# A change to a kernel

A Trainium2 kernel in raw Bass. Each change is traced through the code before it is run; then its result is given, and at the end why.

## The inputs

From the reference program:

~~~python
kernel_name = 'mk_gnn_preln_d2_gnn_r8_99d4df'
~~~

The reference program's inputs, by name, type and shape:

~~~text
x: float32 [6250, 256]
src: int32 [206250]
dst: int32 [206250]
edge_type_8: int32 [206250]
L0_gnn_weight: float32 [8, 256, 256]
L0_gnn_bias: float32 [256]
L1_gnn_W: float32 [256, 256]
L1_gnn_b: float32 [256]
~~~

## The kernel

This version passes the check below. Parts that the changes do not touch are left out, as marked.

~~~python
import concourse.bass as bass
from concourse import mybir
from contextlib import ExitStack
P = 128
LOT = 3
WIN = 16
HALF = 64
LOTS = 11
SUB = 8
SPAN = 4
PAIR = 2
PAD_DST = 30000.0
PAD_NEXT = 31000.0
FAR = 64.0
GROUP = 4
EARLY_GROUPS = 6
STAGED_GROUPS = 3
FIRST_BATCHES = 3
MOVE_SLOTS = 5
BATCH = 5
BATCHES = (5, 5, 5, 5, 5, 5, 5, 3, 2, 2, 2, 2, 1, 1, 2)
HALVES = 2
RING0 = 7
HOTS = 5
AHEAD = 4
LOT_BANKS = 2
LOTS_PER_BANK = 2
NHOT = 8
WRAP = 3
COUNT_BANK = 2
NCOUNT = 3
IOTA_BANK = 5
LEAD = 3
PARTS = ((0, 8), (1, 7), (2, 6), (3, 4, 5))
SEAM = 5
PACE = 3.85
FIRST_WIN = 13
NOUT = 4
LATE_TILE = 30
WIDE = 8
WIDEN_AHEAD = 2
class Dims:
    def __init__(self, n, e, d, rel):
        self.n, self.e, self.d, self.rel = n, e, d, rel
        self.nb = d // P
        self.cps = LOT * LOTS
        self.chunks = -(-e // P)
        self.segs = -(-self.chunks // self.cps)
        self.tiles = -(-(n + HALF) // P)
        self.kt = -(-(self.segs + 1) * LOTS // P)
        self.ncol = self.kt * P * LOT
# ... lines 52 to 55 left out
        self.groups = -(-self.tiles // GROUP)
        self.batches = len(BATCHES)
        ends = [sum(BATCHES[:b + 1]) for b in range(self.batches)]
        assert ends[-1] == self.tiles
        self.batch = [(e - m, e) for e, m in zip(ends, BATCHES)]
        self.group = [(GROUP * g, min(GROUP * (g + 1), self.tiles)) for g in range(self.groups)]
        self.last_rows = n - (P * (self.tiles - 1) - HALF)
def ahead(value):
    return not isinstance(value, int) or value > 0
def program(nc, x, src, dst, etype, w0, b0, w1, b1, out):
    f32, bf16, i32, i16 = mybir.dt.float32, mybir.dt.bfloat16, mybir.dt.int32, mybir.dt.int16
    ALU, ACT, AX = mybir.AluOpType, mybir.ActivationFunctionType, mybir.AxisListType
    D = Dims(x.shape[0], src.shape[0], x.shape[1], w0.shape[0])
    N, E, DF, R, NB, KT, T = D.n, D.e, D.d, D.rel, D.nb, D.kt, D.tiles
    DF3 = 3 * DF
    LIM = 2 * P - WIN
    table0 = nc.dram_tensor("table0", (T * P, DF), f32).ap()
    table1 = nc.dram_tensor("table1", (T * P, 2 * DF), f32).ap()
    table1_any = nc.dram_tensor("table1_any", (T * P, DF3), bf16).ap()
    x1_d = nc.dram_tensor("x1_d", (T * P, DF), f32).ap()
    ends_d = nc.dram_tensor("ends_d", (2, D.ncol + SPAN), f32).ap()
    records = nc.dram_tensor("records", (D.ncol * P + (SPAN + 1) * P, 2), i16).ap()
    offs_d = nc.dram_tensor("offs_d", (KT, P), i32).ap()
    whole = ExitStack()
    with whole:
        def sb(name, shape, dt, ctx=whole):
            return ctx.enter_context(nc.sbuf_tensor(name, shape, dt))
        def sem(name, ctx=whole):
            return ctx.enter_context(nc.semaphore(name))
# ... lines 85 to 89 left out
        LE = LOT * P
# ... lines 91 to 100 left out
        ps_slot = whole.enter_context(nc.psum_tensor("ps_slot", [P, 6, 512], f32))
        ps_proj = whole.enter_context(nc.psum_tensor("ps_proj", [P, 512], f32))
        ps_aux = whole.enter_context(nc.psum_tensor("ps_aux", [P, 512], f32))
        with ExitStack() as pro:
# ... lines 105 to 108 left out
            S = {k: sem("p_" + k) for k in names}
            BT = 5
            XL = [(a, min(a + BT, T)) for a in range(0, T, BT)]
            NX = len(XL)
            s_t0 = sem("p_t0")
            s_x = [sem(f"p_x_{i}") for i in range(len(XL))]
            er = [sb(f"er{i}", [P, KT, LE], i32, pro) for i in range(4)]
            rec = sb("rec", [P, KT, LE, 2], i16, pro)
# ... lines 117 to 121 left out
            KC = KT * LOT
# ... lines 123 to 148 left out
            FULLT = (N - HALF) // P
# ... lines 150 to 163 left out
                def compare_ends():
                    eng.wait_ge(S["ends"], 1)
                    eng.wait_ge(S["padf"], 1)
                    eng.dma_start(ends_d[:, D.ncol:D.ncol + SPAN], padf[:, :]).then_inc(S["endw"], 16)
                    for i in range(2):
                        eng.dma_start(ends_d[i, 0:D.ncol].rearrange("(k p q) -> p k q", p=P, q=LOT),
                                      ends[:, i, :].rearrange("p (k q) -> p k q", q=LOT)).then_inc(S["endw"], 16)
                    eng.wait_ge(S["endw"], 48)
                    for i, (r, o) in enumerate(((1, 0), (0, 1))):
                        eng.dma_start(near[:, i, :], ends_d[r, o:o + D.ncol].rearrange("(p c) -> p c", p=P)).then_inc(S["near"], 16)
                def window_starts():
                    eng.wait_ge(S["rel"], 1)
                    eng.dma_start(offs_d, relT[:, :]).then_inc(S["offw"], 16)
                    eng.wait_ge(S["offw"], 16)
                    row = offs_d.rearrange("(o k) p -> o (k p)", o=1)[:, 0:D.segs * LOTS].rearrange("o (s j) -> o s j", j=LOTS)
                    eng.dma_start(offr[:, :, 0:LOTS], row).then_inc(S["offrd"], 16)
# ... lines 180 to 206 left out
                def store_records():
                    eng.wait_ge(S["rec"], 2)
                    eng.dma_start(records[0:D.ncol * P, :].rearrange("(k p j) q -> p k (j q)", p=P, j=LE),
                                  rec[:, :, :, :].rearrange("p k j q -> p k (j q)")).then_inc(S["recw"], 16)
                    eng.dma_start(records[D.ncol * P:(D.ncol + SPAN + 1) * P, :].rearrange("(c e) q -> c (e q)", c=SPAN + 1), padr[:, :]).then_inc(S["recw"], 16)
                def root(li):
                    a, b = XL[li]
                    eng.wait_ge(S["agg"], li + 1)
                    eng.activation(rs[:, a:b], mv[:, a:b, 1], ACT.Sqrt, bias=eps[:, :]).then_inc(S["sd"], 1)
                def first(li):
                    eng.wait_ge(S["nbias"], li + 1)
                    a, b = XL[li]
                    for t in range(a, b):
                        last = eng.activation(xres[:, t, :], xres[:, t, :], ACT.Relu, scale=rs[:, t:t + 1], bias=nb[:, t:t + 1])
                    last.then_inc(S["h32"], 1)
                def copy_weights(r):
                    eng.wait_ge(S["wtp"], r + 1)
                    eng.activation(w0t[:, r, :, :].rearrange("p b o -> p (b o)"), ps_slot[:, (n_edge + r) % 6, 0:NB * DF], ACT.Copy).then_inc(S["wcp"], 1)
                def copy_keys(i):
                    eng.wait_ge(S["etp"], i + 1)
                    dest = (idxT[:, :], keyT[:, :])[i // KT]
                    k = i % KT
                    m = min(P, D.cols // LOT - k * P)
                    eng.activation(dest[:, k * LE:k * LE + m * LOT].rearrange("p (l q) -> p q l", q=LOT),
                                   ps_slot[:, i % 6, 0:LE].rearrange("p (q l) -> p q l", q=LOT)[:, :, 0:m], ACT.Copy).then_inc(S["acp"], 1)
# ... lines 232 to 287 left out
            def _(eng):
                seg_f, base, rel, orig = (small[:, i, :] for i in range(4))
                ne = [0]
                def step(ins):
                    ne[0] += 1
                    ins.then_inc(S["epse"], 1)
                    if ahead(ne[0]):
                        eng.wait_ge(S["epse"], ne[0])
# ... lines 296 to 308 left out
                def edge_offsets():
                    step(eng.tensor_reduce(base, ends[:, 0, :].rearrange("p (k q) -> p k q", q=LOT), AX.X, ALU.min))
                    step(eng.tensor_tensor(rel, base, orig, ALU.subtract))
                    step(eng.tensor_scalar(rel, rel, 0.0, float(LIM), ALU.max, ALU.min))
                    step(eng.tensor_tensor(base, rel, orig, ALU.add))
                def edge_keys():
                    bc = small[:, 1, :].unsqueeze(2).to_broadcast([P, KT, LE])
                    step(eng.tensor_tensor(ef[2][:, :, :], ef[3][:, :, :], bc, ALU.subtract))
                    step(eng.scalar_tensor_tensor(ef[1][:, :, :], er[2][:, :, :], float(WIN), ef[2][:, :, :], ALU.mult, ALU.add))
                def edge_sources():
                    eng.tensor_scalar(ef[0][:, :, :], er[1][:, :, :], float(HALF), None, ALU.add).then_inc(S["edge"], 1)
                def stats(li):
                    a, b = XL[li]
                    n_x = (a == 0) + (min(b, FULLT + 1) > max(a, 1)) + (b == T)
                    eng.wait_ge(s_x[li], 16 * n_x)
                    for t in range(a, b):
                        last = eng.bn_stats(st6[:, t, :], xres[:, t, :])
                    last.then_inc(S["stat"], 1)
                    eng.wait_ge(S["stat"], li + 1)
                    for t in range(a, b):
                        last = eng.bn_aggr(mv[:, t, :], st6[:, t, :])
                    last.then_inc(S["agg"], 1)
                def scales(li):
                    a, b = XL[li]
                    eng.wait_ge(S["sd"], li + 1)
                    eng.reciprocal(rs[:, a:b], rs[:, a:b]).then_inc(S["rstd"], 1)
                    eng.wait_ge(S["rstd"], li + 1)
                    eng.scalar_tensor_tensor(nb[:, a:b], mv[:, a:b, 0], -1.0, rs[:, a:b], ALU.mult, ALU.mult).then_inc(S["nbias"], 1)
                def chunks_below(first_i, end_i):
                    eng.wait_ge(S["wst"], 1)
                    for i in range(first_i, end_i, 2):
                        eng.tensor_scalar(below[:, i, :], wst[:, :], ends[:, 1, i:i + 1], None, ALU.is_gt).then_inc(S["below_odd"], 1)
                def copy_starts():
                    eng.wait_ge(S["etp"], n_edge)
                    eng.tensor_copy(relT[:, :], ps_slot[0:KT, (n_edge - 1) % 6, 0:P]).then_inc(S["ecp"], 1)
                    eng.wait_ge(S["ecp"], 1)
                    eng.memset(small[:, 5, 0:1], 0.0).then_inc(S["rel"], 1)
# ... lines 346 to 373 left out
                CHECK_PARTS = 11
# ... lines 375 to 451 left out
        def shared(layer):
            return dict(table=(table0, table1_any)[layer], table1=table1_any, out=out, idxT=idxT, ident=ident,
                        w0t=w0t, w1=w1, b1=b1, bias0=bias0, dinv=dinv, ps_slot=ps_slot, ps_proj=ps_proj,
                        ps_aux=ps_aux, x=x, src=src, dst=dst, etype=etype, x1_d=x1_d)
# ... lines 456 to 464 left out
def finishing(nc, D, layer, V, ctx, path):
    f32, bf16 = mybir.dt.float32, mybir.dt.bfloat16
    ALU, ACT = mybir.AluOpType, mybir.ActivationFunctionType
    first = layer == 0
    R = D.rel if first else 1
    NB, DF, DF3, T = D.nb, D.d, 3 * D.d, D.tiles
    xres, ps_proj, dinv = V.get("xres"), V["ps_proj"], V["dinv"]
    def sb(name, shape, dt):
        return ctx.enter_context(nc.sbuf_tensor(f"{name}_{path}{layer}", shape, dt))
    def sem(name):
        return ctx.enter_context(nc.semaphore(f"{path}{layer}_{name}"))
# ... lines 476 to 492 left out
    E = {k: sem("e_" + k) for k in ("stat", "agg", "cnt", "v2", "sd", "r2", "a", "ab", "h32", "hi", "r1",
                                    "mid", "lo", "st", "y", "z", "o", "self_mm", "deg", "xin")}
    def tile_io(eng, t, n=None):
# ... lines 496 to 531 left out
    def finish_dve(eng, t, n=None):
# ... lines 533 to 563 left out
    def scale(eng, t, n):
        eng.wait_ge(s_proj, n + 1)
        eng.scalar_tensor_tensor(y[:, :], ps_proj[:, 0:DF], dinv[:, bass.ds(t, 1)], V["bias1"][:, :],
                                 ALU.mult, ALU.add).then_inc(s_x1, 1)
    def leaky(eng, n):
        eng.wait_ge(s_x1, n + 1)
        eng.scalar_tensor_tensor(h32[:, :], y[:, :], 0.2, y[:, :], ALU.mult, ALU.max).then_inc(E["y"], 1)
    def residual(eng, n):
        eng.wait_ge(E["y"], n + 1)
        eng.wait_ge(E["xin"], 16 * (n + 1))
        if ahead(16 * n):
            eng.wait_ge(E["o"], 16 * n)
        eng.tensor_tensor(z[:, :], h32[:, :], x1[:, :], ALU.add).then_inc(E["z"], 1)
    def project(eng, t, part, act_share=True):
# ... lines 578 to 597 left out
def project_at(t):
    return (t + 1) * LOTS + (1 if t >= LATE_TILE else 3), (t + 1) * LOTS + (3 if t >= LATE_TILE else 7)
def chain_at(t):
    base = (t + 1) * LOTS + (5 if t >= LATE_TILE else 9)
    return base, base + 1, base + 2
class Plan:
    def __init__(self, D):
        self.nlot = D.segs * LOTS
# ... lines 606 to 629 left out
        stored = [chain_at(end - 1)[2] + (5 if end > LATE_TILE else 7) for _, end in D.batch]
        stored[-1] = self.nlot + SEAM
        self.units, self.stash, self.pieces = [], [], {}
# ... lines 633 to 636 left out
        while todo or half or n < self.tail:
# ... lines 638 to 643 left out
            while (half or todo) and pe + 1.2 <= limit and len(self.pieces.get(n, ())) < (2 if n < self.counts_end else 4):
                if n < self.counts_end and (n in self.pieces or n - 1 in self.pieces):
                    break
                if not half:
                    u = self.choose(D, n, todo, counted, stored)
                    if u is None:
                        break
                    if u[0] >= EARLY_GROUPS and self.moved is None:
                        raise ValueError("the sums of the first groups have not left")
                    todo.discard(u)
                    if not self.stash or self.stash[-1][0] != u[1]:
                        self.stash.append((u[1], n, len(self.units)))
                    self.units.append((u[0], u[1], u[0] not in started, len(self.stash) - 1))
                    started.add(u[0])
                self.pieces.setdefault(n, []).append((len(self.units) - 1, half))
                half = 1 - half
                pe += 0.1 + 0.45 * BATCHES[self.units[-1][1]]
                if not half and self.moved is None and len(self.units) == EARLY_GROUPS * FIRST_BATCHES:
                    self.moved, self.moved_slot = len(self.units), n + 2
            n += 1
        self.work = n
        self.first_slot, self.last_slot = {}, {}
        for m in sorted(self.pieces):
            for u, half in self.pieces[m]:
                self.first_slot.setdefault(u, m)
                self.last_slot[u] = m
        self.group_done = {g: max(i for i, u in enumerate(self.units) if u[0] == g) for g in range(D.groups)}
        ready = sorted((max(self.last_slot[self.group_done[g]] + 1, self.tail + 2), t)
                       for g, (a, end) in enumerate(D.group) for t in range(a, end))
        order = [u for n in sorted(self.pieces) for u in self.pieces[n]]
        early = sum(len(self.pieces[n]) for n in self.pieces if n < self.counts_end)
        self.bank = [0 if i < early else (i - early) % 4 for i in range(len(order))]
        self.before = [max([j for j in range(i) if self.bank[j] == self.bank[i]], default=None) for i in range(len(order))]
        self.fin, slot, here = {}, self.tail, 0
        self.order = [t for _, t in ready]
# ... lines 679 to 688 left out
    def place_widening(self, D):
        self.wide = [(u, t) for u, x in enumerate(self.units) for t in range(BATCHES[x[1]])]
        self.wide_first, self.used_first = [], []
        for u, x in enumerate(self.units):
            m = BATCHES[x[1]]
            self.wide_first.append(self.wide_first[-1] + BATCHES[self.units[u - 1][1]] if u else 0)
            self.used_first.append(self.used_first[-1] + BATCHES[self.units[u - 1][1]] - 1 if u else 0)
        self.widen = {}
        slot = 0
        for i, (u, t) in enumerate(self.wide):
            free = self.last_slot[self.wide[i - WIDE][0]] if i >= WIDE else 0
            slot = max(slot, free, self.first_slot[u] - WIDEN_AHEAD)
            self.widen.setdefault(slot, []).append(i)
    def place_counts(self):
        self.count_buf, self.count_before, self.count_turn = [], [], []
        last = {}
        turns = [0] * 5
        for u in range(len(self.units)):
            n = self.first_slot[u]
            allowed = 2 if n < self.counts_end + 4 else 3 if n < self.nlot + 4 else 5
            buf = min(range(allowed), key=lambda i: last.get(i, -1))
            self.count_buf.append(buf)
# ... lines 711 to 713 left out
            last[buf] = u
    def choose(self, D, n, todo, counted, stored):
        def fits(g, b):
            if self.moved is None:
                return g < EARLY_GROUPS and b < FIRST_BATCHES
            if EARLY_GROUPS <= g < 2 * EARLY_GROUPS:
                return n >= self.moved_slot + MOVE_SLOTS
            return n >= max(counted[-1], self.moved_slot + MOVE_SLOTS) + (MOVE_SLOTS if g < EARLY_GROUPS else 0)
        ready = [u for u in todo if n >= max(counted[u[0]], stored[u[1]]) and fits(*u)]
        if not ready:
            return None
        now = self.stash[-1][0] if self.stash else 0
        return min(ready, key=lambda u: (u[1] != now, u[1], u[0]))
def both_layers(nc, D, V):
    f32, bf16, i16, i32 = mybir.dt.float32, mybir.dt.bfloat16, mybir.dt.int16, mybir.dt.int32
    ALU, ACT, AX = mybir.AluOpType, mybir.ActivationFunctionType, mybir.AxisListType
    f32r = mybir.dt.float32r
    R, NB, DF, DF3, T, SEGS = D.rel, D.nb, D.d, 3 * D.d, D.tiles, D.segs
    DF2 = 2 * DF
    NQ = NB * R
    W = R * WIN
    LIM = 2 * P - WIN
    MW = T * PAIR
    NW = D.nw
    HW = P // HALVES
    HSUB = HW // SUB
    GC = GROUP * P
    PL = Plan(D)
# ... lines 742 to 744 left out
    sums_d = nc.dram_tensor("sums_d", (P, NB, EARLY_GROUPS * GC), f32).ap()
    degrees_d = nc.dram_tensor("degrees_d", (D.sets * P, SUB), f32).ap()
    u8 = mybir.dt.uint8
    counts_d = nc.dram_tensor("counts_d", (T * HALVES, P, T * HW), u8).ap()
    dense_bank = (ps_aux[:, :], ps_slot[:, COUNT_BANK + 3, :], ps_slot[:, COUNT_BANK + 2, :], ps_slot[:, COUNT_BANK + 1, :])
    close_bank = (ps_slot[:, 0, 0:DF], ps_slot[:, 1, 0:DF], ps_slot[:, 2, 0:DF], ps_proj[:, 0:DF])
    NCLOSE = len(close_bank)
    with ExitStack() as ctx:
        def sb(name, shape, dt):
            return ctx.enter_context(nc.sbuf_tensor(f"{name}_f", shape, dt))
        def sem(name):
            return ctx.enter_context(nc.semaphore(f"f_{name}"))
        acc = sb("acc", [P, NQ, (WRAP + 1) * P], f32)
        rows = sb("rows", [P, RING0 * LOT * DF], f32)
        rows0 = rows[:, :].rearrange("p (k c d) -> p k c d", c=LOT, d=DF)
        onehot = sb("onehot", [P, HOTS, LOT, W], f32)
# ... lines 761 to 769 left out
        LOOK = (SPAN + 1) * P
# ... lines 771 to 789 left out
        UNIT = GROUP * HALVES * BATCH * HW
# ... lines 791 to 795 left out
        HC = (EARLY_GROUPS - STAGED_GROUPS) * GC + T * P - 2 * EARLY_GROUPS * GC
# ... lines 797 to 800 left out
        OWN = 2 * NOUT + 8
# ... lines 802 to 818 left out
        s_b3 = sem("bias_moved")
        s_rows = [sem(f"rows{k}") for k in range(RING0)]
        s_gap = sem("gap")
        s_oh = sem("onehot")
        s_deg = sem("degrees")
        s_do = [sem(f"degrees_out{b}") for b in range(D.sets)]
        s_di = [sem(f"degrees_in{b}") for b in range(D.sets)]
        s_pe = sem("lot_summed")
        s_acc = sem("lot_added")
        s_ring = sem("acc_ring")
# ... lines 829 to 852 left out
        s_xt = [sem(f"xt{i}") for i in range(2)]
        s_st = [sem(f"stored{i}") for i in range(2)]
        E = {k: sem("e_" + k) for k in ("x0", "x1", "stat", "agg", "v2", "sd", "r2", "a", "ab", "h32", "hi", "lo")}
        s_zero = sem("zero")
# ... lines 857 to 862 left out
        def ring_ops(s):
            return sum((1 if r % WRAP == 0 else 0) * 2 + (1 if (r - 1) % WRAP else 0) for r in range(1, s))
        def ring_before(s):
            if s == 0:
                return 0
            return ring_ops(s) + (1 if s % WRAP == 0 else 0)
        def block_of(t):
            return (t % WRAP) * P
        FILLS = -(-LOTS // LOTS_PER_BANK)
        def fill_of(n):
            s, j = divmod(n, LOTS)
            return s * FILLS + j // LOTS_PER_BANK
        def lots_until(f):
            s, i = divmod(f, FILLS)
            return s * LOTS + min((i + 1) * LOTS_PER_BANK, LOTS)
        def lot_part(n):
            a = (n % LOTS) % LOTS_PER_BANK * NQ * WIN
            return ps_slot[:, fill_of(n) % LOT_BANKS, a:a + NQ * WIN]
        def look_of(t):
            return t * D.nw // P
        def parts_of(t):
            return 1 if t in (0, T - 1) else 2
        def counts_stored(g):
            end = D.group[g][1]
            parts = 16 * sum(parts_of(t) for t in range(end))
            return [(s_cw[i], parts) for i in range(2)] + [(s_co[i], 16 * end) for i in range(2)]
        def parts_stored(t):
            return [sum(16 if k >= D.batch[-1][0] else 32 for k in range(i, t + 1, 2)) for i in range(2)]
        def x_home(t):
            return xlast if t == T - 1 else xt[:, t % 2, :]
        def counts_of(u):
            g, b = PL.units[u][0:2]
            h = (D.group[g][1] - D.group[g][0]) * HALVES
            m = BATCHES[b] * HW
            return abufs[PL.count_buf[u]][:, 0:h * m].rearrange("p (h c) -> p h c", h=h)
        def wide_of(i, u):
            g = PL.units[u][0]
            return wide[:, i % WIDE, 0:(D.group[g][1] - D.group[g][0]) * P].bitcast(f32r)
        def count_bank(w):
            return ps_slot[:, COUNT_BANK + w % NCOUNT, :]
        def turned(b):
            return count_bank(PL.turn_win[b]).bitcast(bf16)
        def piece_no(u, half):
            return 2 * u + half
        def group_columns(g, moved):
            n = (D.group[g][1] - D.group[g][0]) * P
            if g >= 2 * EARLY_GROUPS:
                return sums_h, (g - EARLY_GROUPS - STAGED_GROUPS) * GC, n
            if g >= EARLY_GROUPS:
                return sums_e, (g - EARLY_GROUPS) * GC, n
            if not moved:
                return sums_e, g * GC, n
            if g >= STAGED_GROUPS:
                return sums_h, (g - STAGED_GROUPS) * GC, n
            return sums_l, g * GC, n
        LAST = len(PL.stash) - 1
        last_rows = rows[:, 0:BATCHES[-1] * DF2].rearrange("p (t d) -> p t d", d=DF2)
        def stash_of(k):
            return last_rows if k == LAST else stash[:, k % 2, :, :]
        def parts_home(t):
            a = D.batch[-1][0]
            return last_rows[:, t - a, :] if t >= a else hs[:, t % 2, :]
        def place(t):
            g, i = divmod(t, GROUP)
            home, a, _ = group_columns(g, True)
            return home, a + i * P
        def chain_slots(t):
            if t < T - 2:
                return chain_at(t)
            base = PL.nlot + 1 + 2 * (t - (T - 2))
            return base, base + 1, base + 2
        STAGE_A = {chain_slots(t)[0]: t for t in range(T)}
        STAGE_B = {chain_slots(t)[1]: t for t in range(T)}
        STAGE_C = {chain_slots(t)[2]: t for t in range(T)}
# ... lines 937 to 939 left out
        def _(eng):
            eng.iota(iota_m[:, :], [[int(FAR), PAIR], [1, T]], base=0, channel_multiplier=0,
                     allow_small_or_imprecise_dtypes=True).then_inc(s_iota, 1)
            def look(b):
                if b > 0:
                    eng.wait_ge(s_kw, 2 * b)
                eng.indirect_dma_start(recs[:, :], None, V["records"],
                                       bass.IndirectOffsetOnAxis(ap=V["firstx"][:, b:b + 1], axis=0)).then_inc(s_look[b % 2], 16)
            def fetch(b):
                eng.wait_ge(s_off, b + 1)
                for i in range(SPAN):
                    eng.indirect_dma_start(recs[:, i * 2 * P:(i + 1) * 2 * P], None, V["records"],
                                           bass.IndirectOffsetOnAxis(ap=record[:, i:i + 1], axis=0)).then_inc(s_rec, 16)
            for n in range(PL.nlot):
                if n in PL.look:
                    look(PL.look[n])
                if n in PL.fetch:
                    fetch(PL.fetch[n])
                k = n % RING0
                if n >= RING0:
                    eng.wait_ge(s_pe, n - RING0 + 1)
                for c in range(LOT):
                    eng.indirect_dma_start(rows0[:, k, c, :], None, V["table0"],
                                           bass.IndirectOffsetOnAxis(ap=idxT[:, n * LOT + c:n * LOT + c + 1], axis=0)).then_inc(s_rows[k], 16)
            for k in range(T):
                eng.wait_ge(s_lk, k + 1)
                eng.wait_ge(s_xi[k % NOUT], 16 * (k // NOUT + 1))
                if k >= NOUT:
                    eng.wait_ge(s_o[k % NOUT], 16 * (k // NOUT))
                eng.tensor_tensor(zz[:, k % NOUT, :], hh[:, k % 4, :], xin[:, k % NOUT, :], ALU.add).then_inc(s_z, 1)
        @block.sync
        def _(eng):
            def load_x(t):
                if t == T - 1:
                    eng.wait_ge(E["x0"], 2)
                elif t >= 2:
                    eng.wait_ge(s_st[t % 2], 32 * (t // 2))
                if t == 0:
                    eng.wait_ge(E["x0"], 1)
                    eng.dma_start(xt[HALF:P, 0, :], V["x"][0:HALF, :]).then_inc(s_xt[0], 16)
                elif t == T - 1:
                    eng.dma_start(xlast[0:D.last_rows, :], V["x"][D.n - D.last_rows:D.n, :]).then_inc(s_xt[t % 2], 16)
                else:
                    eng.dma_start(xt[:, t % 2, :], V["x"][t * P - HALF:(t + 1) * P - HALF, :]).then_inc(s_xt[t % 2], 16)
            def store(t):
                eng.wait_ge(E["hi"], t + 1)
                eng.wait_ge(E["lo"], t + 1)
                if t < D.batch[-1][0]:
                    eng.dma_start(table1[t * P:(t + 1) * P, :], hs[:, t % 2, :]).then_inc(s_st[t % 2], 16)
                eng.dma_start(x1_d[t * P:(t + 1) * P, :], x_home(t)).then_inc(s_st[t % 2], 16)
            def load_stash(k):
                b, slot, u = PL.stash[k]
                a, end = D.batch[b]
                if k == LAST:
                    return
                if k >= 2:
                    eng.wait_ge(s_dn, piece_no(PL.stash[k - 1][2], 0))
                for i in range(2):
                    eng.wait_ge(s_st[i], parts_stored(end - 1)[i])
                eng.dma_start(stash[:, k % 2, 0:end - a, :], table1[a * P:end * P, :].rearrange("(t p) d -> p t d", p=P)).then_inc(s_hsin[k % 2], 16)
            def load_counts(u):
                g, b = PL.units[u][0:2]
                before = PL.count_before[u]
                if before is not None:
                    eng.wait_ge(s_wide, PL.wide_first[before] + BATCHES[PL.units[before][1]])
                elif PL.count_buf[u] == 2:
                    eng.wait_ge(s_cnt, D.nsub)
# ... lines 1007 to 1009 left out
                for done, value in counts_stored(g):
                    eng.wait_ge(done, value)
                (h, h_end), (a, end) = D.group[g], D.batch[b]
                eng.dma_start(counts_of(u), counts_d[h * HALVES:h_end * HALVES, :, a * HW:end * HW].rearrange("h p c -> p h c")).then_inc(s_ab[PL.count_buf[u]], 16)
            def move_away():
                eng.wait_ge(s_da, piece_no(PL.moved, 0))
                eng.dma_start(sums_d, sums_e[:, :, :]).then_inc(s_away, 16)
            def move_back():
                eng.wait_ge(s_away, 16)
                for done, value in counts_stored(D.groups - 1):
                    eng.wait_ge(done, value)
                eng.dma_start(sums_l, sums_d[:, :, 0:STAGED_GROUPS * GC]).then_inc(s_back, 16)
                eng.wait_ge(s_cnt, D.nsub)
                eng.dma_start(sums_h[:, :, 0:(EARLY_GROUPS - STAGED_GROUPS) * GC], sums_d[:, :, STAGED_GROUPS * GC:EARLY_GROUPS * GC]).then_inc(s_back, 16)
            def load_second():
                eng.wait_ge(s_proj, T)
                eng.wait_ge(s_ring, ring_ops(SEGS))
                eng.dma_start(w1s, V["w1"].rearrange("(b p) o -> p b o", p=P)).then_inc(s_w1, 16)
                eng.dma_start(bias1, V["b1"].rearrange("(o d) -> o d", o=1).to_broadcast([P, DF])).then_inc(s_w1, 16)
            def load_x1(k):
                t = PL.order[k]
                if k >= NOUT:
                    eng.wait_ge(s_z, k - NOUT + 1)
                else:
                    eng.wait_ge(s_proj, T)
                    eng.wait_ge(s_ring, ring_ops(SEGS))
                for i in range(2):
                    eng.wait_ge(s_st[i], parts_stored(t)[i])
                eng.dma_start(xin[:, k % NOUT, :], x1_d[t * P:(t + 1) * P, :]).then_inc(s_xi[k % NOUT], 16)
            def windows_of(b):
                return min(P, D.nsub - b * P), b * (P // D.nw)
            def degrees_out(b):
                m = windows_of(b)[0]
                eng.wait_ge(s_deg, b + 1)
                eng.dma_start(degrees_d[b * P:b * P + m, :], degrees[0:m, b % 2, :]).then_inc(s_do[b], 16)
            def degrees_in(b):
                m, t = windows_of(b)
                eng.wait_ge(s_do[b], 16)
                with nc.allow_non_contiguous_dma(reason="a thousand degrees change from windows to partitions"):
                    eng.dma_start(dinv[:, t:t + m // D.nw],
                                  degrees_d[b * P:b * P + m, :].rearrange("(t w) s -> (w s) t", w=D.nw)).then_inc(s_di[b], 16)
            def put_out(k):
                t = PL.order[k]
                eng.wait_ge(s_z, k + 1)
                if t == 0:
                    eng.dma_start(V["out"][0:HALF, :], zz[HALF:P, k % NOUT, :]).then_inc(s_o[k % NOUT], 16)
                elif t == T - 1:
                    eng.dma_start(V["out"][D.n - D.last_rows:D.n, :], zz[0:D.last_rows, k % NOUT, :]).then_inc(s_o[k % NOUT], 16)
                else:
                    eng.dma_start(V["out"][t * P - HALF:(t + 1) * P - HALF, :], zz[:, k % NOUT, :]).then_inc(s_o[k % NOUT], 16)
            eng.wait_ge(s_bp, 5)
            eng.dma_start(bias3[:, :], bias_w).then_inc(s_b3, 16)
            loaded_u, loaded_k, stored = 0, 0, 0
            for n in range(PL.slots + 4):
                if n < PL.nlot and n % LOTS == (5 if n >= 2 * LOTS else 0):
                    load_x(n // LOTS)
                if n == PL.nlot - 1:
                    load_x(T - 1)
                if n in PL.degree_out:
                    degrees_out(PL.degree_out[n])
                if n in PL.degree_in:
                    degrees_in(PL.degree_in[n])
                if n - 1 in STAGE_C:
                    store(STAGE_C[n - 1])
                    stored = STAGE_C[n - 1] + 1
                while loaded_u < len(PL.units) and PL.first_slot[loaded_u] <= n + 4 and D.batch[PL.units[loaded_u][1]][1] <= stored:
                    k = PL.units[loaded_u][3]
                    if k == loaded_k:
                        load_stash(k)
                        loaded_k += 1
                    load_counts(loaded_u)
                    loaded_u += 1
                if n == PL.moved_slot:
                    move_away()
                if n == PL.counts_end:
                    move_back()
                if n == PL.tail - 2:
                    load_second()
                for k in PL.fin.get(n + 1, ()):
                    if k >= NOUT:
                        put_out(k - NOUT)
                    load_x1(k)
            for k in range(T - NOUT, T):
                put_out(k)
            for i in range(NOUT):
                eng.wait_ge(s_o[i], 16 * ((T + NOUT - 1 - i) // NOUT))
        @block.scalar
        def _(eng):
            def wrap(s):
                eng.wait_ge(s_acc, s * LOTS)
                eng.activation(acc[:, :, 0:P], acc[:, :, WRAP * P:(WRAP + 1) * P], ACT.Copy).then_inc(s_ring, 1)
            def clear(a, done):
                eng.activation(acc[:, :, a:a + P], ident[:, :].unsqueeze(1).to_broadcast([P, NQ, P]), ACT.Copy, scale=0.0).then_inc(done, 1)
            def clear_tile(t):
                eng.wait_ge(s_proj, t + 1)
                clear(block_of(t), s_ring)
            def evacuate(w):
                h = w // HSUB
                if w % HSUB == 0 and h >= 2:
                    eng.wait_ge(s_cw[h % 2], 16 * sum(parts_of(t) for t in range(h // HALVES)))
                    eng.wait_ge(s_own, h - 1)
                eng.wait_ge(s_cnt, w + 1)
                eng.activation(staging[:, h % 2, :, (w % HSUB) * SUB:(w % HSUB + 1) * SUB],
                               count_bank(w)[:, 0:SPAN * MW].rearrange("p (d t) -> p t d", t=T), ACT.Copy).then_inc(s_ev, 1)
            def copy_keys(b):
                if b >= 2:
                    eng.wait_ge(s_hot, P * (b - 1))
                eng.wait_ge(s_tp, b + 1)
                keys, lows = (turned(b)[:, i * SPAN * P:(i + 1) * SPAN * P].rearrange("p (s w) -> p s w", s=SPAN) for i in range(2))
                eng.activation(key_e[:, b % 2, :, :, :].rearrange("p w s q -> p s w q"),
                               keys.unsqueeze(3).to_broadcast([P, SPAN, P, 2]), ACT.Copy).then_inc(s_ke, 1)
                eng.activation(lo_e[:, b % 2, :, :].rearrange("p w s -> p s w"), lows, ACT.Copy).then_inc(s_ke, 1)
            def own_columns(h):
                t = h // HALVES
                return t * HW, (t + 1) * HW
            def store_others(h):
                a, b = own_columns(h)
                flat = staging[:, h % 2, :, :].rearrange("p t w -> p (t w)")
                eng.wait_ge(s_ev, (h + 1) * HSUB)
                if a > 0:
                    eng.dma_start(counts_d[h, :, 0:a], flat[:, 0:a]).then_inc(s_cw[h % 2], 16)
                if b < T * HW:
                    eng.dma_start(counts_d[h, :, b:T * HW], flat[:, b:T * HW]).then_inc(s_cw[h % 2], 16)
            def store_own(h):
                a, b = own_columns(h)
                eng.wait_ge(s_own, h + 1)
                eng.dma_start(counts_d[h, :, a:b], own[:, h % 2, :]).then_inc(s_co[h % 2], 16)
            def stage_a(t):
                eng.wait_ge(E["v2"], t + 1)
                eng.activation(r2[:, :], v2[:, :], ACT.Sqrt).then_inc(E["sd"], 1)
            def stage_b(t):
                eng.wait_ge(E["ab"], t + 1)
                if t >= 2:
                    eng.wait_ge(s_st[t % 2], 32 * (t // 2))
                eng.activation(hs[:, t % 2, DF:DF2], x_home(t), ACT.Relu, scale=ab[:, 0:1], bias=ab[:, 1:2]).then_inc(E["h32"], 1)
                eng.wait_ge(E["h32"], t + 1)
                eng.activation(parts_home(t)[:, 0:DF].bitcast(f32r), hs[:, t % 2, DF:DF2], ACT.Copy).then_inc(E["hi"], 1)
            def widen(i):
                u, t = PL.wide[i]
                if i >= WIDE:
                    v, q = PL.wide[i - WIDE]
                    if q == BATCHES[PL.units[v][1]] - 1:
                        eng.wait_ge(s_dn, piece_no(v, 1) + 1)
                    else:
                        eng.wait_ge(s_used, PL.used_first[v] + q + 1)
                eng.wait_ge(s_ab[PL.count_buf[u]], 16 * PL.count_turn[u])
                counts = counts_of(u)[:, :, t * HW:(t + 1) * HW]
                eng.activation(wide_of(i, u).rearrange("p (h c) -> p h c", c=HW), counts, ACT.Copy).then_inc(s_wide, 1)
            def build_gap(n):
                if n >= 2:
                    eng.wait_ge(s_oh, n - 1)
                for c in range(LOT):
                    last = eng.activation(gap[:, n % 2, c, :], iota[:, :], ACT.Abs, scale=-1.0, bias=V["key"][:, n * LOT + c:n * LOT + c + 1])
                last.then_inc(s_gap, 1)
            def build_onehot(n):
                eng.wait_ge(s_gap, n + 1)
                if n >= HOTS:
                    eng.wait_ge(s_pe, n - HOTS + 1)
                eng.activation(onehot[:, n % HOTS, :, :], gap[:, n % 2, :, :], ACT.Relu, scale=-1.0, bias=1.0).then_inc(s_oh, 1)
            def copy_numbers():
                eng.wait_ge(s_nt, 1)
                eng.activation(number_rows[:, 0:SPAN * P], turned_numbers[:, 0:SPAN * P], ACT.Copy).then_inc(s_nr, 1)
                eng.activation(number_rows[0:MW, SPAN * P:(SPAN + 1) * P], turned_numbers[0:MW, SPAN * P:(SPAN + 1) * P], ACT.Copy).then_inc(s_nr, 1)
            build_gap(0)
            for n in range(AHEAD):
                build_gap(n + 1)
                build_onehot(n)
# ... lines 1177 to 1179 left out
            for n in range(PL.slots):
                if n + AHEAD < PL.nlot:
                    if n + AHEAD + 1 < PL.nlot:
                        build_gap(n + AHEAD + 1)
                    build_onehot(n + AHEAD)
# ... lines 1185 to 1191 left out
                s, j = divmod(n, LOTS)
                if n < PL.nlot and s > 0:
                    if j == 0 and s % WRAP == 0:
                        wrap(s)
                    if j == 2 and s % WRAP == 0:
                        eng.wait_ge(s_ring, ring_before(s))
                        clear(WRAP * P, s_ring)
                    if j == 10 and (s - 1) % WRAP:
                        clear_tile(s - 1)
                if n in STAGE_A:
# ... lines 1202 to 1210 left out
        def _(eng):
            def values(a, most, why):
                return nc.values_load_multi_w_load_instructions(
                    a, engines=(mybir.EngineType.DVE,), min_val=0, max_val=most, skip_runtime_bounds_check_because=why)[1]
            def starts(s):
                return values(V["offr"][0:1, s, 0:LOTS], LIM, "the window starts are clamped to 0..LIM when they are computed")
            def accumulate(n, off):
                s, j = divmod(n, LOTS)
                eng.wait_ge(s_pe, lots_until(fill_of(n)))
                if n > 0:
                    eng.wait_ge(s_acc, n)
                if n == 0:
                    eng.wait_ge(s_zero, 2)
                if n == LOTS:
                    eng.wait_ge(s_zero, WRAP + 1)
                if j == 0 and s > 0:
                    eng.wait_ge(s_ring, ring_before(s))
                a = block_of(s)
# ... lines 1229 to 1231 left out
            def stage_a(t):
                eng.wait_ge(s_proj, t + 1)
                eng.wait_ge(s_xt[t % 2], 16 * (t // 2 + 1))
                eng.tensor_tensor(x_home(t), ps_proj[:, 0:DF], x_home(t), ALU.add).then_inc(E["x1"], 1)
                eng.wait_ge(E["x1"], t + 1)
                eng.bn_stats(st6[:, :], x_home(t)).then_inc(E["stat"], 1)
                eng.wait_ge(s_di[look_of(t)], 16)
                eng.wait_ge(E["stat"], t + 1)
                eng.tensor_scalar(v2[:, 1:2], dinv[:, t:t + 1], 1.0, None, ALU.add)
                eng.bn_aggr(mv[:, :], st6[:, :]).then_inc(E["agg"], 1)
                eng.wait_ge(E["agg"], t + 1)
                eng.tensor_scalar(v2[:, 0:1], mv[:, 1:2], 1e-5, None, ALU.add).then_inc(E["v2"], 1)
            def stage_b(t):
                eng.wait_ge(E["sd"], t + 1)
                eng.reciprocal(r2[:, :], r2[:, :]).then_inc(E["r2"], 1)
                eng.wait_ge(E["r2"], t + 1)
                eng.tensor_scalar(dinv[:, t:t + 1], r2[:, 1:2], 1.0, None, ALU.mult)
                eng.tensor_tensor(ab[:, 0:1], r2[:, 0:1], r2[:, 1:2], ALU.mult).then_inc(E["a"], 1)
                eng.wait_ge(E["a"], t + 1)
                eng.scalar_tensor_tensor(ab[:, 1:2], mv[:, 0:1], -1.0, ab[:, 0:1], ALU.mult, ALU.mult).then_inc(E["ab"], 1)
            def stage_c(t):
                eng.wait_ge(E["hi"], t + 1)
                eng.tensor_tensor(parts_home(t)[:, DF:DF2].bitcast(f32r), hs[:, t % 2, DF:DF2], parts_home(t)[:, 0:DF], ALU.subtract).then_inc(E["lo"], 1)
            def offsets(b, step):
# ... lines 1256 to 1260 left out
                found = recs[:, :].rearrange("p (e q) -> p e q", q=2)[:, :, 0]
                done = 2 * (b * (SUB + 1) + sum(len(part) for part in PARTS[:step]))
                for v in PARTS[step]:
                    if done > 0:
# ... lines 1265 to 1269 left out
                    done += 2
                if step == len(PARTS) - 1:
                    eng.wait_ge(s_less, done)
                    eng.tensor_scalar(record[:, :], n_less[:, 0:SUB].rearrange("p (i q) -> p i q", q=PAIR)[:, :, 0],
# ... lines 1274 to 1290 left out
            def build_hot(w):
                b, k = divmod(w, P)
                eng.wait_ge(s_ke, 2 * (b + 1))
                if w >= NHOT:
                    eng.wait_ge(s_cnt, w - NHOT + 1)
                if w == 0:
                    eng.wait_ge(s_np, 1)
                eng.tensor_tensor(hot_m[:, w % NHOT, :, :].rearrange("p s (m q) -> p s m q", q=2),
                                  m_numbers.rearrange("p (m q) -> p m q", q=2).unsqueeze(1).to_broadcast([P, SPAN, MW // 2, 2]),
                                  key_e[:, b % 2, k, :, :].unsqueeze(2).to_broadcast([P, SPAN, MW // 2, 2]), ALU.is_equal)
                eng.tensor_tensor(hot_lo[:, w % NHOT, :, :], lo_numbers,
                                  lo_e[:, b % 2, k, :].unsqueeze(1).to_broadcast([P, P, SPAN]), ALU.is_equal).then_inc(s_hot, 1)
            def add_own(h):
                eng.wait_ge(s_ev, (h + 1) * HSUB)
                if h >= 2:
                    eng.wait_ge(s_co[h % 2], 16 * (h // 2))
                t, d = h // HALVES, (h % HALVES) * HW
                eng.tensor_tensor(own[:, h % 2, :], staging[:, h % 2, t, :], identb[:, d:d + HW], ALU.add).then_inc(s_own, 1)
            def add_dense(u, half):
                i = piece_no(u, half)
                first = PL.units[u][2]
                g = PL.units[u][0]
                home, a, n = group_columns(g, u >= PL.moved)
                eng.wait_ge(s_dn, i + 1)
                if first and EARLY_GROUPS <= g < 2 * EARLY_GROUPS:
                    eng.wait_ge(s_away, 16)
                if first and g >= 2 * EARLY_GROUPS:
                    eng.wait_ge(s_cnt, D.nsub)
                if u >= PL.moved and g < EARLY_GROUPS:
                    eng.wait_ge(s_back, 32)
                if i >= 2:
# ... lines 1322 to 1353 left out
            for n in range(PL.slots):
                ended = n - 1
                if 0 <= ended < PL.nlot and ended + 1 == lots_until(fill_of(ended)):
                    for lot in range(lots_added, ended + 1):
                        s, j = divmod(lot, LOTS)
# ... lines 1359 to 1385 left out
        def _(eng):
            def sum_lot(n):
                o = lot_part(n)
                k = n % RING0
                eng.wait_ge(s_rows[k], 16 * LOT * (n // RING0 + 1))
                eng.wait_ge(s_oh, n + 1)
                f = fill_of(n)
                if f >= LOT_BANKS:
                    eng.wait_ge(s_acc, lots_until(f - LOT_BANKS))
                for b in range(NB):
                    for c in range(LOT):
                        last = eng.matmul(o[:, b * W:(b + 1) * W], rows0[:, k, c, b * P:(b + 1) * P], onehot[:, n % HOTS, c, :],
                                          start=(c == 0), stop=(c == LOT - 1))
                last.then_inc(s_pe, 1)
            def project(t, part):
                a = block_of(t)
# ... lines 1402 to 1407 left out
                for r in range(part * R // 2, (part + 1) * R // 2):
                    for b in range(NB):
                        last = eng.matmul(ps_proj[:, 0:DF], acc[:, b * R + r, a:a + P], V["w0t"][:, r, b, :], start=False,
                                          stop=(r == R - 1 and b == NB - 1))
                if part == 1:
                    last.then_inc(s_proj, 1)
            def count(w):
                eng.wait_ge(s_hot, w + 1)
                if w >= NCOUNT:
                    eng.wait_ge(s_ev, w - NCOUNT + 1)
                if w in turn_of:
                    eng.wait_ge(s_ke, 2 * (turn_of[w] + 1))
                o = count_bank(w)
                for j in range(SPAN):
                    last = eng.matmul(o[:, j * MW:(j + 1) * MW], hot_lo[:, w % NHOT, :, j], hot_m[:, w % NHOT, j, :], start=True, stop=True)
                last.then_inc(s_cnt, 1)
            def turn_keys(b):
                eng.wait_ge(s_kw, 2 * (b + 1))
                if PL.turn_win[b] >= NCOUNT:
                    eng.wait_ge(s_ev, PL.turn_win[b] - NCOUNT + 1)
                for k, of in enumerate((key_w, lo_w)):
                    for i in range(SPAN):
                        last = eng.transpose(turned(b)[:, (k * SPAN + i) * P:(k * SPAN + i + 1) * P], of[:, i, :], identb[:, :])
                last.then_inc(s_tp, 1)
            def dense(u, half):
                g, b, first, k = PL.units[u]
                i = piece_no(u, half)
                m = BATCHES[b]
                o = dense_bank[PL.bank[i]][:, 0:(D.group[g][1] - D.group[g][0]) * P]
                if half == 0 and k == LAST:
                    eng.wait_ge(E["lo"], T)
                elif half == 0:
# ... lines 1440 to 1444 left out
                for t in range(m):
# ... lines 1446 to 1448 left out
                    for p in range(2):
                        last = eng.matmul(o, stash_of(k)[:, t, p * DF + half * P:p * DF + (half + 1) * P].bitcast(f32r), wide_of(w, u),
                                          start=(t == 0 and p == 0), stop=(t == m - 1 and p == 1))
                    if half == 1 and t < m - 1:
                        last.then_inc(s_used, 1)
                last.then_inc(s_dn, 1)
            def project1(k):
# ... lines 1456 to 1460 left out
                else:
                    eng.wait_ge(s_acc, PL.nlot)
                    eng.wait_ge(E["x1"], T)
                    eng.wait_ge(s_w1, 32)
# ... lines 1465 to 1468 left out
            def turn_numbers():
                for i in range(SPAN):
                    eng.transpose(turned_numbers[:, i * P:(i + 1) * P], iota4[:, i * (P // SPAN):(i + 1) * (P // SPAN), :].rearrange("p l s -> p (l s)"), identb[:, :])
                eng.wait_ge(s_iota, 1)
                eng.transpose(turned_numbers[0:MW, SPAN * P:(SPAN + 1) * P], iota_m[:, :], identb[:, :]).then_inc(s_nt, 1)
                eng.wait_ge(s_nr, 2)
                for i in range(SPAN):
                    eng.transpose(numbers[:, i * P:(i + 1) * P], number_rows[:, i * P:(i + 1) * P], identb[:, :])
                eng.transpose(m_numbers, number_rows[0:MW, SPAN * P:(SPAN + 1) * P], identb[0:MW, 0:MW]).then_inc(s_np, 1)
# ... lines 1478 to 1495 left out
def aggregate_any(nc, D, layer, V):
    f32, bf16, i32 = mybir.dt.float32, mybir.dt.bfloat16, mybir.dt.int32
    ALU, AX = mybir.AluOpType, mybir.AxisListType
    first = layer == 0
    R = D.rel if first else 1
    NB, DF, DF3, T, E_, CH = D.nb, D.d, 3 * D.d, D.tiles, D.e, D.chunks
    SW = DF + 4
    NROW = T * P * R
    idxT, ps_slot, ps_aux, dinv, ident = (V[k] for k in ("idxT", "ps_slot", "ps_aux", "dinv", "ident"))
    sums = nc.dram_tensor(f"sums{layer}", (NROW, SW), f32).ap()
    dst_p = nc.dram_tensor(f"dst_p{layer}", (CH * P,), i32).ap()
    typ_p = nc.dram_tensor(f"typ_p{layer}", (CH * P,), i32).ap()
    pad = CH * P - E_
    with ExitStack() as ctx:
        def sb(name, shape, dt):
            return ctx.enter_context(nc.sbuf_tensor(f"{name}_a{layer}", shape, dt))
        def sem(name):
            return ctx.enter_context(nc.semaphore(f"a{layer}_{name}"))
# ... lines 1514 to 1517 left out
        F = finishing(nc, D, layer, dict(V, xres=xres, onef=onef, w1s=w1s, bias1=bias1), ctx, "g")
# ... lines 1519 to 1537 left out
        SETUP, STEPS = 4, 11 if first else 10
        def chunks(body, eng):
            body(0)
            with eng.Fori(1, CH) as c:
                body(c)
        def tiles(body, eng):
            body(0)
            with eng.Fori(1, T - 1) as t:
                body(t)
            body(T - 1)
# ... lines 1548 to 1597 left out
                def body(c):
                    if not isinstance(c, int) or c > 0:
                        if ahead(64 * c):
                            eng.wait_ge(s_ld, 64 * c)
                        eng.wait_ge(s_new, c)
                        eng.sem_inc(F["s_mark"][1], 1)
                    for a, row, col in ((dst_p, drow, dcol), (typ_p, trow, tcol)):
                        part = a[bass.ds(c * P, P)]
                        eng.dma_start(row[:, :], part.rearrange("(o p) -> o p", o=1).to_broadcast([P, P])).then_inc(s_ld, 16)
                        eng.dma_start(col[:, :], part.rearrange("(p o) -> p o", o=1)).then_inc(s_ld, 16)
# ... lines 1608 to 1612 left out
                def step(ins, at=0):
                    n[0] += 1
                    ins.then_inc(s_ch, 1)
                    if ahead(at + n[0]):
                        eng.wait_ge(s_ch, at + n[0])
# ... lines 1618 to 1660 left out
            def _(eng):
                def body(c):
                    eng.wait_ge(s_vals, c + 1)
                    eng.matmul(ps_aux[:, 0:SW], same[:, :], vals[:, :], start=True, stop=True).then_inc(s_mm, 1)
                chunks(body, eng)
# ... lines 1666 to 1668 left out
                def body(t):
                    eng.wait_ge(s_free, t + 1)
                    eng.sem_inc(F["s_mark"][1], 1)
                    eng.dma_start(big[:, :, :].rearrange("p r w -> p (r w)"),
                                  sums[bass.ds(t * (P * R), P * R), :].rearrange("(p r) w -> p (r w)", r=R)).then_inc(s_big, 16)
                    if not first:
                        eng.dma_start(hs[:, :], V["table"][bass.ds(t * P, P), :]).then_inc(s_self, 16)
                    F["tile_io"](eng, t)
# ... lines 1677 to 1681 left out
            def _(eng):
                def body(t):
                    if ahead(CH + 1 + t):
                        eng.wait_ge(s_new, CH + 1 + t)
                    for i in range(R * NB):
                        r, b = divmod(i, NB)
                        last = eng.transpose(ps_slot[:, i // 4, (i % 4) * P:(i % 4 + 1) * P], big[:, r, b * P:(b + 1) * P], ident[:, :])
                    last.then_inc(s_tp, 1)
                    for part in range(2):
                        F["project"](eng, t, part, act_share=False)
                tiles(body, eng)
            @block.scalar
            def _(eng):
                tiles(lambda t: F["finish_act"](eng, t), eng)
# ... lines 1696 to 1721 left out
_INS = ['x', 'src', 'dst', 'edge_type_8', 'L0_gnn_weight', 'L0_gnn_bias', 'L1_gnn_W', 'L1_gnn_b']
def kernel(**inputs):
# ... lines 1724 to 1729 left out
    for name in _INS:
        a = _np.ascontiguousarray(inputs[name])
        arrays[f"in_{name}_dram"] = a
        args.append(nc.dram_tensor(f"in_{name}_dram", a.shape, _mybir.dt.from_np(a.dtype), kind="ExternalInput").ap())
    shape = tuple(inputs['x'].shape)
    args.append(nc.dram_tensor("out_0_dram", shape, _mybir.dt.float32, kind="ExternalOutput").ap())
# ... lines 1736 to 1739 left out
~~~

## The check

Each version is built for the chip and then run in the instruction-level simulator with its race detector on. The run must end, and the outputs must be finite and agree with the reference within bounds. A version can fail by a data race, a semaphore race, a deadlock, NaN or inf, wrong values, a read of memory that it has not written, or a refusal by the build. The simulator fills memory that was never written with NaN and refuses most reads of bytes that still belong to an earlier tile.

## Change 1, to the kernel above

~~~diff
--- before.py
+++ after.py
@@ -18,7 +18,7 @@
 FIRST_BATCHES = 3
 MOVE_SLOTS = 5
 BATCH = 5
-BATCHES = (5, 5, 5, 5, 5, 5, 5, 3, 2, 2, 2, 2, 1, 1, 2)
+BATCHES = (5, 5, 5, 5, 5, 5, 5, 3, 2, 2, 2, 2, 1, 3)
 HALVES = 2
 RING0 = 7
 HOTS = 5
@@ -973,7 +973,7 @@
                 if t == T - 1:
                     eng.wait_ge(E["x0"], 2)
                 elif t >= 2:
-                    eng.wait_ge(s_st[t % 2], 32 * (t // 2))
+                    eng.wait_ge(s_st[t % 2], parts_stored(t - 2)[t % 2])
                 if t == 0:
                     eng.wait_ge(E["x0"], 1)
                     eng.dma_start(xt[HALF:P, 0, :], V["x"][0:HALF, :]).then_inc(s_xt[0], 16)
@@ -1072,7 +1072,7 @@
                 if n - 1 in STAGE_C:
                     store(STAGE_C[n - 1])
                     stored = STAGE_C[n - 1] + 1
-                while loaded_u < len(PL.units) and PL.first_slot[loaded_u] <= n + 4 and D.batch[PL.units[loaded_u][1]][1] <= stored:
+                while loaded_u < len(PL.units) and PL.first_slot[loaded_u] <= n + 4 and (PL.units[loaded_u][3] == LAST or D.batch[PL.units[loaded_u][1]][1] <= stored):
                     k = PL.units[loaded_u][3]
                     if k == loaded_k:
                         load_stash(k)
@@ -1140,9 +1140,11 @@
             def stage_b(t):
                 eng.wait_ge(E["ab"], t + 1)
                 if t >= 2:
-                    eng.wait_ge(s_st[t % 2], 32 * (t // 2))
+                    eng.wait_ge(s_st[t % 2], parts_stored(t - 2)[t % 2])
                 eng.activation(hs[:, t % 2, DF:DF2], x_home(t), ACT.Relu, scale=ab[:, 0:1], bias=ab[:, 1:2]).then_inc(E["h32"], 1)
                 eng.wait_ge(E["h32"], t + 1)
+                if D.batch[-1][0] <= t < T - 2:
+                    eng.wait_ge(s_pe, (PL.nlot - 1) // RING0 * RING0 + 1)
                 eng.activation(parts_home(t)[:, 0:DF].bitcast(f32r), hs[:, t % 2, DF:DF2], ACT.Copy).then_inc(E["hi"], 1)
             def widen(i):
                 u, t = PL.wide[i]
~~~

### Trace

1. The hunks, in order.
- `BATCHES` ends `..., 1, 3` instead of `..., 1, 1, 2`: batch table, stash list, units, `LAST`, `last_rows`, `parts_home`, `parts_stored`.
- `load_x`: wait on `s_st[t % 2]` becomes `parts_stored(t - 2)[t % 2]`.
- The sync loop lets units of stash `LAST` call `load_counts` without waiting for `stored`.
- `stage_b`: the same `s_st` change, plus a wait on `s_pe` before the hi copy for early tiles of the last batch; memory is `rows`.

2. Sizes. Both tuples sum to 50, so `assert ends[-1] == self.tiles` gives T=50. `load_x(n // LOTS)` and `load_x(T - 1)` each load once, and tile 48 must be loaded, only if SEGS=49; hence nlot=539. The last batch is now 47..49.

3. Do the three tiles fit in `rows`? `rows` holds 21·DF columns; `last_rows` takes 3·2·DF = 6·DF, exactly ring slots 0 and 1 (3·DF each). Tile 47 uses columns 0..2DF, inside slot 0; tile 48 spans slots 0 and 1; tile 49 lies in slot 1. In bounds.

4. Can the hi copy of tile 47 overwrite rows that a matmul still reads? `chain_at(47)` is 533, 534, 535, while lots run to 538. The last lot in slot 0 is 538//7·7 = 532, and the wait is `s_pe` ≥ 533. `sum_lot(532)` waited for its gathers, and lot 539 does not exist. `stage_c(47)` waits for `E["hi"]` ≥ 48 before writing lo. Ordered.

5. Could that wait stall Act for ever? Lot 532 needs onehot 532, built at Act slot 528. Its gather needs `s_pe` ≥ 526. `fill_of(532)` is 290, so its PSUM bank needs `s_acc` ≥ `lots_until(288)` = 530. All precede Act slot 534. Dense pieces up to slot 532 need widenings placed no later than their slots. No cycle in the printed lines.

6. Tiles 48 and 49 get no new wait. Their chains start at 540 and 542, after project of the last segment; DVE `stage_a` waits `s_proj`. Project's own wait on `s_acc` is left out, but segment 48's lots run through 538, and waiting for its finished sum implies all `s_pe`.

7. `s_st` values. Tiles below 47 add 32, tiles 47..49 add 16. For t=2 the wait is `parts_stored(0)[0]` = 32, equal to before; t=25 gives 12·32 = 384, also equal. For t=48, even tiles 0..46 give 768. For t=49, odd tiles give 23·32+16 = 752; the old 768 could not be reached before store 49. `load_x(49)` still takes the `E["x0"]` branch.

8. Is `hs[:, 1]` free for tile 49, although tile 47 skips the table store? `store(47)` waits for hi and lo ≥ 48 before its x1 DMA, and 752 includes that DMA. For tile 48, 768 covers both stores of tile 46. Mixed counts cannot satisfy these waits early: store 48 follows `load_x(48)`, and store 49 follows `stage_b(49)`.

9. Table rows. `load_stash` reads only up to tile 46 for nonlast batches, and returns for `LAST`. Thus the missing table row of tile 47 has no reader.

10. Early `load_counts`. `stored[-1]` is 544, so a `LAST` unit can start at 544, load at sync slot 540 and widen on Act at 542. Stores 48 and 49 come on sync at 543 and 545. Under the old condition Act would hold on `s_ab` before `stage_b(49)` at 543, while sync waited for that tile. Now the load goes first, and `counts_stored` concerns counts, not tile 49.

11. Could a reused count buffer block sync? The wait is `s_wide` of an earlier unit. Five buffers are allowed from slot 543. Act's chains for 48 and 49 need stores 46 and 47, both issued by sync slot 536, and their x loads at 533 and 538. Nothing before the late load_x1 needs stores 48 or 49, so the delay ends. Part of `load_counts` and the places of buffers 3 and 4 are left out.

12. Wide ring. Three tiles per unit: entries 0..7 can be early; reuse of a `LAST` entry is at that unit's `last_slot`, ≥ 544, after `stage_b(49)`. PE dense waits `E["lo"]` ≥ 50, from `stage_c(49)` at DVE slot 544. `s_used` gains 2 per unit, matching `BATCHES[...] - 1`.

13. Weighing. The riskiest access is hi of tile 47 written over ring slot 0 while lots continue; `eng.wait_ge(s_pe, (PL.nlot - 1) // RING0 * RING0 + 1)` closes it. The remaining doubt is an unseen alias of `rows` beyond 4·DF or an unseen slot order on DVE. The forecast is a pass.

Verdict before the run: it passes the check (chance of passing: 75 in 100).

### Result

The version passed the check. It also gave the right result on a Trainium2 chip.

## Why change 1 passed

A near version deadlocked:

~~~text
DeadlockException: Deadlock detected!
simulate(): machine quiescent with 8 timeline(s) still parked — deadlock:
  Core 0: ACT waits for SP, SP waits for ACT.
  The program has branches, so an instruction said to be still to come may never run.
  Core 0: ACT is stuck at I-16713 (Activation, kernel.py:1144): f_stored1 (Sem219) is 752 and must be >= 768. SP I-7955 (DMACopy, kernel.py:989) would add 16, but comes 1 instruction after I-7954, where SP is stuck.
  Core 0: SP is stuck at I-7954 (EventSemaphore, just before kernel.py:989): f_e_hi (Sem230) is 49 and must be >= 50. ACT I-16715 (Activation, kernel.py:1148) would add 1, but comes 1 instruction after I-16713, where ACT is stuck.
[cut]
~~~

From that version to this one:

~~~diff
--- before.py
+++ after.py
@@ -974,5 +974,5 @@
                     eng.wait_ge(E["x0"], 2)
                 elif t >= 2:
-                    eng.wait_ge(s_st[t % 2], 32 * (t // 2))
+                    eng.wait_ge(s_st[t % 2], parts_stored(t - 2)[t % 2])
                 if t == 0:
                     eng.wait_ge(E["x0"], 1)
@@ -1141,5 +1141,5 @@
                 eng.wait_ge(E["ab"], t + 1)
                 if t >= 2:
-                    eng.wait_ge(s_st[t % 2], 32 * (t // 2))
+                    eng.wait_ge(s_st[t % 2], parts_stored(t - 2)[t % 2])
                 eng.activation(hs[:, t % 2, DF:DF2], x_home(t), ACT.Relu, scale=ab[:, 0:1], bias=ab[:, 1:2]).then_inc(E["h32"], 1)
                 eng.wait_ge(E["h32"], t + 1)
~~~

The easiest place to break is the reuse of `hs[:, 1]` for tile 49 in `stage_b`. With T = 50 the last batch is now tiles 47 to 49. `store` writes `table1` only `if t < D.batch[-1][0]`, so tile 47 adds 16 to `s_st[1]` instead of 32. Odd tiles 1 to 47 give 23·32 + 16 = 752.

The near version's wait, `32 * (t // 2)`, asks for 768 at t = 49. The message shows exactly that: `f_stored1` is 752 and must be >= 768. The missing 16 belongs to the `x1_d` DMA of tile 49 itself, behind SP's wait on `f_e_hi`, 49 of 50. ACT would raise that only after the stuck activation, so the wait closes on itself. The rule comes from the code; the message confirms the pair.

`parts_stored(t - 2)[t % 2]` asks for 752, every increment through tile 47, including its `x1_d` store, which follows hi and lo at 48. In the earlier kernel the last batch began at 48, so tile 47 made both stores and 24·32 = 768 was met. The same edit in `load_x` changes no number: tiles 2 to 48 wait on stores no later than tile 46's, each of which adds 32, and tile 49 takes the `E["x0"]` branch.

The trace in hindsight. Steps 7 and 8 decided it: they found 752, and that "the old 768 could not be reached before store 49", which is the near version's deadlock. The numbers 533, 290, 530 and 768 recount.

Step 6 rested on `project`, whose wait is partly left out, and step 11 on left-out parts of `load_counts` and `place_counts`. Step 10's account of the old load condition is not run and depends on the actual first slots, which are not printed.

The pass settles for the simulator that no unseen alias of `rows` or slot order on DVE breaks this version; the right result on the chip is separate evidence.

To carry over. When a batch boundary moves and some tiles skip a store, recount every wait that assumed a fixed increment per tile. Check above all the last tile's wait, where the missing increment may come only from that tile's own later store.
